# A change to a kernel

A Trainium2 kernel in raw Bass. Each change is traced through the code before it is run; then its result is given, and at the end why.

## The inputs

From the reference program:

~~~python
kernel_name = 'mk_adaln_ffn_d2_seqx_r4_87d449'
~~~

The reference program's inputs, by name, type and shape:

~~~text
x: float32 [64, 64, 1024]
cond_128: float32 [64, 128]
fside_S_0: float32 [64]
L0_cond_weight: float32 [64, 16, 9]
L0_cond_c_weight: float32 [64, 128]
L0_ffn_weight: float32 [1024, 1024]
L1_cond_W0: float32 [128, 128]
L1_cond_b0: float32 [128]
L1_cond_W1: float32 [128, 128]
L1_cond_b1: float32 [128]
L1_cond_W2: float32 [128, 8]
L1_cond_b2: float32 [8]
L1_cond_weight: float32 [8, 64, 64, 1]
L1_cond_bias_k: float32 [8, 64]
L1_ffn_W: float32 [1024, 1024]
L1_ffn_b: float32 [1024]
L1_ffn_A: float32 [1024, 32]
L1_ffn_Bmat: float32 [32, 1024]
L1_ffn_LiMEs: float32 [8, 32]
~~~

## The kernel

This version passes the check below. Parts that the changes do not touch are left out, as marked.

~~~python
from contextlib import ExitStack
import numpy as np
import concourse.bass as bass
from concourse import mybir
F32 = mybir.dt.float32
F16 = mybir.dt.float16
BF16 = mybir.dt.bfloat16
U32 = mybir.dt.uint32
I32 = mybir.dt.int32
ALU = mybir.AluOpType
ACT = mybir.ActivationFunctionType
AX = mybir.AxisListType
P = 128
B, CH, L = 64, 64, 1024
# ... lines 15 to 17 left out
MB = L // PH
MW = MB + 1
NT = B // 2
NL = L // P
HALF = L // 2
NK, HID = 8, 128
R, E = 32, 8
ZR = R + E
NTOK = B * CH
NANCH = NTOK // 2
NJ = NANCH // P
ZW = 64 + ZR
QMAX = 127.0
HALF_BIAS = 1536.0
MAGIC = 12582912.0 + 0x6600
EXPMASK = 0x7F800000
TOP = 13
X_TOP = 14
RING = 6
ORD = 4
KEPT = NT - ORD
SAVED = NT - RING
# ... lines 40 to 45 stand in the diff
SPLIT = 3 + LEAD
PHW = GRP * 2 * MW
BATCHES = ((0, 28), (28, 30), (30, NT))
PACK = {}
PACK_W = 0
for _name, _n in (("condT", B), ("w_ctx", GRP * P), ("fside", GRP), ("mw0", HID), ("mw1", HID), ("mw2", NK), ("mb01", 2), ("mb2", NK),
                  ("w8", NL * E), ("a", NL * R), ("limes", R), ("mixb", CH), ("limes4", 4 * R)):
    PACK[_name] = slice(PACK_W, PACK_W + _n)
    PACK_W += _n
PACK_1 = PACK["w8"].start
def program(nc, x, x_phases, conv_taps, pack, w_nat, w_rows, w_q, mix_w, mix_rows, w_b, b_ffn, out):
    ctx = ExitStack()
    with ctx:
        ctx.enter_context(nc.allow_non_contiguous_dma(reason="small weights"))
        def sb(name, shape, dt):
            return ctx.enter_context(nc.sbuf_tensor(name, shape, dt))
        sems = {}
        def sem(name):
            if name not in sems:
                sems[name] = ctx.enter_context(nc.semaphore(name))
            return sems[name]
# ... lines 67 to 69 left out
        ffn_wT = sb("ffn_wT", [P, 2, NL, L], F16)
        wq_nat = ffn_wT[:, :, :, :].rearrange("p a c l -> p (a c l)").bitcast(F32)
        ring = sb("ring", [P, RING, L], F32)
# ... lines 73 to 76 left out
        wqT = sb("wqT", [P, PH, L], BF16)
        wqT_flat = wqT[:, :, :].rearrange("p a l -> p (a l)").bitcast(F16)
        z_parts = wqT_flat[0:3 * R + 5, 0:NTOK]
        mix_home = sb("mix_home", [P, 4 * L], F32)
# ... lines 81 to 83 left out
        x_in = sb("x_in", [P, 3, L], F32)
# ... lines 85 to 87 left out
        x_part = split_flat[:, 0:2 * L].rearrange("p (a n) -> p a n", a=2)
        yb = sb("yb", [P, 2, 8, MB], F32)
        yv = sb("yv", [P, 8, MB], F32)
        yq_both = sb("yq_both", [P, 2, L], BF16)
        yq = yv[:, :, :].bitcast(F16).rearrange("p s (m w) -> p s m w", w=2)[:, :, :, 0]
        yqT = yq_both[:, :, :].rearrange("p a (s m) -> p a s m", s=PH)
        f_all = sb("f_all", [P, 2 * L + 8], F16)
        f_both = f_all[:, 0:2 * L].rearrange("p (a l) -> p a l", a=2)
        f16 = f_both[:, 0, :]
        abs_junk = f_all[:, L:2 * L].bitcast(BF16)
        phase_junk = f_all[:, L:2 * L + 8].bitcast(BF16)
        x1 = sb("x1", [P, 2, L], F32)
        wst = sb("wst", [P, 2, L], F32)
        wsc_b = sb("wsc_b", [P, L], F32)
        bias_b = sb("bias_b", [P, E], F32)
        x_more = sb("x_more", [P, 2, L], F32)
        row_bias = sb("row_bias", [P, L], F32)
# ... lines 105 to 170 left out
        unscale = sb("unscale", [P, NT], F32)
# ... lines 172 to 174 left out
        b_parts = sb("b_parts", [3 * R + 5, L], F16)
# ... lines 176 to 183 left out
        pair_top = sb("pair_top", [P, PAIRS], F32)
# ... lines 185 to 192 left out
        def bank(n, k=1):
            return ps[:, n * 512:(n + k) * 512]
        ps_conv, ps_mix, ps_tr, ps_small, ps_dense = bank(0, 2), bank(2, 2), bank(4), bank(5), bank(6, 2)
        ps_trh = ps_tr.bitcast(F16)
        ps_g = bank(2, 4)
        ends_dram = nc.dram_tensor("ends_scratch", [3, NT, P], F16, kind="Internal").ap()
        rows_dram = nc.dram_tensor("rows_scratch", [4, L], F16, kind="Internal").ap()
        aggb_dram = nc.dram_tensor("aggb_scratch", [B * CH], F32, kind="Internal").ap()
        x1_dram = nc.dram_tensor("x1_scratch", [NT, P, L], F32, kind="Internal").ap()
        x2_dram = nc.dram_tensor("x2_scratch", [SAVED, P, L], F32, kind="Internal").ap()
        def acc_bank(t, h):
            if t == 0:
                return bank(2 + h)
            return bank(6) if h == 0 and t < NT - 2 else bank(h)
        def agg_bank(j):
            return bank(3 + j % 2)
        def rank_bank(t):
            return bank(7) if t < NT - 4 else ps_tr
        def dense_bank(n, h):
            return bank(6 + h) if n % 2 == 0 else bank(h)
        def delta_bank(n, h):
            return bank(2 + 2 * (n % 2) + h)
        def pair_banks(j):
            return bank(6 + j % 2), bank(0), bank(7 - j % 2)
# ... lines 217 to 231 left out
        def xb(n):
            s = n % NXB
            if s == 0:
                return x_ph[:, 2, 0:L]
            if s < 4:
                return x_in[:, s - 1, :]
            return x1[:, s - 4, :] if s < 6 else wst[:, s - 6, :]
        def t_stage(q, r):
            return x_more[:, r, :] if q % 3 == 0 else stage_b[r] if q == 1 else wst[:, r, :]
        t_homes = (x_ph[:, :, :].rearrange("p s n -> p (s n)")[:, 0:2 * L].bitcast(F16), wqT_flat[:, NTOK:2 * NTOK],
                   mix_flat[:, 0:4 * L], mix_flat[:, 4 * L:8 * L])
# ... lines 243 to 248 left out
        def x_tile(j, i):
            return ring[:, x2_slot(ORD + 2 * j + i), :]
# ... lines 251 to 260 left out
        def _(sp):
            def load_wq(o):
                sp.dma_start(wq_nat[:, o * L:(o + 1) * L], w_q[o * P:(o + 1) * P, :]).then_inc(sem(f"wq_loaded{o}"), 16)
# ... lines 264 to 336 left out
            def fetch_x1(n):
                t = ORDER[n]
# ... lines 339 to 346 left out
                elif n < NXB:
                    sp.wait_ge(sem("t_lo_ready"), 6)
                else:
                    sp.wait_ge(sem(f"xb_moved{n % NXB}"), 32 * (n // NXB))
                sp.wait_ge(sem(f"x1_saved{t % 2}"), 16 * (t // 2 + 1))
                sp.dma_start(xb(n), x1_dram[t]).then_inc(sem(f"xb_moved{n % NXB}"), 16)
            def fetch_x2(n):
                t = ORDER[n]
                if n < RING + ORD:
                    sp.wait_ge(sem("dense_ready"), 2 * (n - RING) + 2)
                else:
                    sp.wait_ge(sem("s_lo_ready"), 2 * ((n - RING - ORD) // 2 + 1))
# ... lines 359 to 416 left out
        def _(pe):
            mm, tr = nc.tensor.matmul, nc.tensor.transpose
            def wq_transposed(o):
# ... lines 420 to 423 left out
                q = wq_nat[:, o * L:(o + 1) * L].bitcast(F16).rearrange("p (m e w) -> p e m w", e=PH, w=2)
                for e in range(PH):
                    last = tr(bank(6 + o % 2).bitcast(F16)[:, e * P:(e + 1) * P], q[:, e, :, 0], identh[:, :])
                last.then_inc(sem("wqT_psum"), 1)
            def wq_scales_out(h):
# ... lines 429 to 433 left out
                for o in range(4 * h, 4 * h + 4):
                    last = mm(ps_mix[:, o * P:(o + 1) * P], wq_scale[:, o:o + 1].to_broadcast([P, P]), ident[:, :], start=True, stop=True)
                last.then_inc(sem("wsc_psum"), 1)
            def agg_weights(j):
# ... lines 438 to 441 left out
                for n in range(4 * j, 4 * j + 4):
                    o = n % 2 * 8 * NT
                    last = mm(agg_bank(n // 2)[:, o:o + 8 * NT], kw[:, n * P:(n + 1) * P], att_sets.rearrange("p t s -> p (t s)"), start=True, stop=True)
                last.then_inc(sem("agg_psum"), 1)
            def split_conv(t):
# ... lines 447 to 451 left out
                lo, hi = slice(0, P // 2), slice(P // 2, P)
                here, there = slice(0, MB), slice(1, MW)
                parts = ((0, 0), (1, 0), (0, 1))
                def part(i, g, o, k, w, view, first=False, last=False):
                    a, n = parts[i]
                    return mm(ps_conv[o, g * 2 * MB:(g + 1) * 2 * MB], conv_h[k, n, g, w.start + o.start:w.start + o.stop], xp[k, a, g, :, view],
                              start=first and i == 0, stop=last and i == 2, skip_group_check=True)
                for g in range(GRP):
                    if g == 2:
                        wait(pe, "f_ready", 2 * t - 4)
                    for i in range(3):
                        part(i, g, lo, slice(0, P), slice(P, 2 * P), here, first=g % 2 == 0)
                        part(i, g, hi, slice(0, P), slice(0, P), there, first=g % 2 == 0)
                for g in range(2):
                    for i in range(3):
                        part(i, g, lo, hi, slice(0, P), there, last=g == 1)
                        part(i, g + 2, lo, lo, slice(0, P), there, last=g == 1)
                        part(i, g, hi, lo, slice(P, 2 * P), here, last=g == 1)
                        last = part(i, g + 2, hi, hi, slice(P, 2 * P), here, last=g == 1)
                last.then_inc(sem("conv_ready"), 1)
            def conv(t):
# ... lines 473 to 475 left out
                lo, hi = slice(0, P // 2), slice(P // 2, P)
                here, there = slice(0, MB), slice(1, MW)
                def part(g, o, k, w, view, first=False, last=False):
                    return mm(ps_conv[o, g * 2 * MB:(g + 1) * 2 * MB], conv_w[k, g, w.start + o.start:w.start + o.stop], xp[k, g, :, view],
                              start=first, stop=last, skip_group_check=True)
                for g in range(GRP):
                    if g == 2 and t > 3:
                        wait(pe, "f_ready", 2 * t - 4)
                    part(g, lo, slice(0, P), slice(P, 2 * P), here, first=g % 2 == 0)
                    part(g, hi, slice(0, P), slice(0, P), there, first=g % 2 == 0)
                for g in range(2):
                    part(g, lo, hi, slice(0, P), there, last=g == 1)
                    part(g + 2, lo, lo, slice(0, P), there, last=g == 1)
                    part(g, hi, lo, slice(P, 2 * P), here, last=g == 1)
                    last = part(g + 2, hi, hi, slice(P, 2 * P), here, last=g == 1)
# ... lines 491 to 493 left out
            def x_total(t):
# ... lines 495 to 498 left out
                mm(ps_small[:, 140:141], ones_b[:, :], top, start=True, stop=True).then_inc(sem("x_total_psum"), 1)
            def batch_total(n):
# ... lines 501 to 504 left out
                mm(ps_small[:, 142:142 + hi - lo], ones_b[:, :], tops, start=True, stop=True).then_inc(sem("total_psum"), 1)
# ... lines 506 to 514 left out
            def mix(t):
# ... lines 516 to 522 left out
                for k in range(NL):
                    for j in range(2):
                        for e in range(2):
                            b, l = slice(e * CH, (e + 1) * CH), k * P + j * 64
                            last = mm(bank(2 + e)[j * 64:(j + 1) * 64, k * CH:(k + 1) * CH], x1[b, t % 2, l:l + 64], mixT[b, t, :],
                                      start=True, stop=True)
                last.then_inc(sem("mix_ready"), 2)
            def int_product(t, h, lo=0, hi=PH):
# ... lines 531 to 540 left out
                for p in range(lo, hi):
                    last = mm(acc_bank(t, h), yqT[:, t % 2, p, :], wqT[:, p, h * HALF:(h + 1) * HALF], start=p == 0, stop=p == PH - 1)
# ... lines 543 to 552 left out
            def z_bias_sums():
                pe.wait_ge(sem("z_w_ready"), 1)
                for n, c in ((0, 0), (1, 64)):
                    for k in range(NL):
                        last = mm(bank(7)[64:ZW, 0:1], z_w[:, k, c:c + ZR], ones16[:, 0:1],
                                  start=n == 0 and k == 0, stop=n == 1 and k == NL - 1)
                last.then_inc(sem("z_col_psum"), 1)
            def rank_pair(t):
# ... lines 561 to 572 left out
                if t < KEPT:
                    for k in range(NL):
                        o = 64 * (k % 2)
                        last = mm(rank[o:o + ZR, 0:2 * P], z_f[:, k, :], x2_sums[:, s:s + 2, k, :],
                                  start=k < 2, stop=k >= NL - 2, skip_group_check=True)
                    last.then_inc(sem("z_psum"), 1)
                    return
                for k in range(NL):
                    mm(rank[0:ZW, 0:2 * P], z_w[:, k, :], x2_cols[:, s:s + 2, 0, k, :], start=k == 0, stop=False, skip_group_check=True)
                for k in range(NL):
                    o = 64 * (k % 2)
                    last = mm(rank[o:o + ZR, 0:2 * P], z_w[:, k, 0:ZR], x2_cols[:, s:s + 2, 1, k, :],
                              start=False, stop=k >= NL - 2, skip_group_check=True)
                last.then_inc(sem("z_psum"), 1)
            anchors = zT.rearrange("p (j a e) -> p j a e", a=P, e=2)
            def logits_out(j):
# ... lines 589 to 593 left out
                return mm(ps_small[:, o:o + 2 * E], anchors[0:ZR, j, :, 1], gate_w[:, :], start=True, stop=True)
            def dense(n, h, lo=0, hi=NL):
# ... lines 596 to 607 left out
                for k in range(lo, hi):
                    for i, (a, w) in enumerate(((0, 0), (0, 1), (1, 0))):
                        last = mm(o, x2_cols[:, x2_slot(n), a, k, :], ffn_wT[:, w, k, h * HALF:(h + 1) * HALF],
# ... lines 611 to 613 left out
            def warm(n):
                for _ in range(n):
                    mm(bank(3), ones_b[:, :], ones_b[:, :].unsqueeze(1).to_broadcast([P, 4, P]), start=True, stop=True)
# ... lines 617 to 619 left out
            for g in range(GRP):
                last = mm(ps_small[:, 128 + g * B:128 + (g + 1) * B], pk[:, PACK["w_ctx"]][:, g * P:(g + 1) * P],
                          pk[:, PACK["condT"]], start=True, stop=True)
            last.then_inc(sem("ctx_psum"), 1)
            mm(bank(2)[:, 0:B], pk[:, PACK["mw0"]], pk[:, PACK["condT"]], start=True, stop=True).then_inc(sem("mlp_psum"), 1)
            warm(2)
            pe.wait_ge(sem("h_act"), 1)
            mm(bank(2)[:, 64:64 + B], pk[:, PACK["mw1"]], h0[:, :], start=True, stop=True).then_inc(sem("mlp_psum"), 1)
            warm(2)
            pe.wait_ge(sem("h_act"), 2)
            mm(bank(2)[0:B, 128:128 + NK], h1[:, :], pk[:, PACK["mw2"]], start=True, stop=True).then_inc(sem("mlp_psum"), 1)
# ... lines 631 to 633 left out
            mm(bank(3)[:, 0:NT], att_rep[:, :, :, :].rearrange("b s k e -> b (s k e)"), pair_of[:, :], start=True, stop=True).then_inc(sem("mlp_psum"), 1)
            tr(bank(2)[0:NK, 192:192 + B], att_n[:, :], ident[0:B, 0:B]).then_inc(sem("mlp_psum"), 1)
# ... lines 636 to 643 left out
            mm(bank(2)[0:B, 256:256 + CH], attT[:, :], pk[0:NK, PACK["mixb"]], start=True, stop=True).then_inc(sem("mlp_psum"), 1)
            tr(bank(2)[0:R, 384:384 + E], pk[0:E, PACK["limes"]], ident[0:E, 0:E]).then_inc(sem("mlp_psum"), 1)
# ... lines 646 to 670 left out
            mm(ps_small[:, 300:309], s_top[:, 0:1].to_broadcast([9, P]), ident[0:9, 0:9], start=True, stop=True).then_inc(sem("s_top_psum"), 1)
# ... lines 672 to 678 left out
            for c in range(3, NT):
# ... lines 680 to 698 left out
                if c == W_BOUND + 1:
                    pe.wait_ge(sem("w_max_ready"), 2)
                    mm(ps_small[:, 300:301], w_top[:, 0:1].to_broadcast([1, P]), ident[0:1, 0:1], start=True, stop=True).then_inc(sem("w_top_psum"), 1)
# ... lines 702 to 750 left out
            mm(ps_small[:, 128:130], g_top[:, 0:1].to_broadcast([2, P]), ident[0:2, 0:2], start=True, stop=True).then_inc(sem("g_top_psum"), 1)
# ... lines 752 to 759 left out
            for i in range(4):
                for k in range(4):
                    q = slice(k * 32, (k + 1) * 32)
                    last = mm(bank(2 + k)[0:R, i * P:(i + 1) * P], limes_n[q, i, :], gateT[q, :], start=True, stop=True)
# ... lines 764 to 767 left out
            def z_top_out():
                pe.wait_ge(sem("z_top_ready"), 1)
                for i in range(2):
                    last = mm(ps_small[:, 128 + i * NT:128 + (i + 1) * NT], z_col4[:, i:i + 1].to_broadcast([NT, P]), ident[0:NT, 0:NT], start=True, stop=True)
                last.then_inc(sem("z_top_psum"), 1)
            def delta(n):
                t = ORDER[n]
                pe.wait_ge(sem("z_parts_ready"), (t // 8 + 1) % 4 + 1)
                if n == 0:
                    pe.wait_ge(sem("b_parts_ready"), 2)
                    pe.wait_ge(sem("b_rows_loaded"), 80)
                    pe.wait_ge(sem("z_rows_loaded"), 80)
                wait(pe, "delta_added", 2 * (n - 1))
                for h in range(2):
                    last = mm(delta_bank(n, h), z_parts[:, t * P:(t + 1) * P], b_parts[:, h * HALF:(h + 1) * HALF], start=True, stop=True)
                last.then_inc(sem("delta_ready"), 1)
            def x2_part(j, i, half):
                return lambda a, k: x_home(j, i)[:, a, (4 * half + k) * P:(4 * half + k + 1) * P]
            def s_part(j, i, s):
                return lambda a, k: s_home(j, i)[:, s, a, k * P:(k + 1) * P]
            def w_part_of(row, col):
# ... lines 789 to 798 stand in the diff
                pe.wait_ge(sem("x_lo_ready"), 2 * j + 2)
                wait(pe, "pair_folded", 7 * (j - 1) + 6 if j else 0)
                if j == 0:
                    pe.wait_ge(sem("folded"), 2 * ORD - 3)
                product(sum_a, x2_part(j, 0, 0), w_part_of(0, 0), True)
                for n in deltas[0]:
                    delta(n)
                pe.wait_ge(sem("s_lo_ready"), 2 * j + 2)
                wait(pe, "pair_folded", 7 * (j - 1) + 4 if j else 0)
                if j == 0:
                    pe.wait_ge(sem("t_lo_ready"), 8)
                    pe.wait_ge(sem("folded"), 2 * ORD - 1)
                product(sum_b, s_part(j, 1, 1), t_part(0, 0), True)
                for n in deltas[1]:
                    delta(n)
                pe.wait_ge(sem("pair_folded"), 7 * j + 1)
                product(sum_a, s_part(j, 0, 0), t_part(1, 1), False)
                for n in deltas[2]:
                    delta(n)
                pe.wait_ge(sem("pair_folded"), 7 * j + 2)
                product(sum_b, s_part(j, 0, 1), w_part_of(1, 1), False)
                for n in deltas[3]:
                    delta(n)
                pe.wait_ge(sem("pair_folded"), 7 * j + 3)
                product(sum_a, s_part(j, 1, 0), t_part(0, 1), False)
                for n in deltas[4]:
                    delta(n)
                if j == 0:
                    z_max_out()
                wait(pe, "pair_folded", 7 * j)
                product(sum_c, x2_part(j, 0, 1), w_part_of(1, 0), True)
                for n in deltas[5]:
                    delta(n)
# ... lines 832 to 846 stand in the diff
            def wq_out(o):
                act.wait_ge(sem("wqT_psum"), o + 1)
                A(wqT[:, :, o * P:(o + 1) * P], bank(6 + o % 2).bitcast(F16).rearrange("p (e c) -> p e c", e=PH),
                  ACT.Copy, bias=-HALF_BIAS).then_inc(sem("wqT_ready"), 1)
            def agg_out(j):
                act.wait_ge(sem("agg_psum"), j // 2 + 1)
                A(mixT[:, :, 16 * j:16 * j + 16].rearrange("p t (n s) -> p t n s", n=2), agg_bank(j).rearrange("p (n t s) -> p t n s", n=2, s=8), ACT.Copy).then_inc(sem("agg_ready"), 1)
            def row_sums(t):
                wait(act, "x1_ready", 2 * t + 2)
                wait(act, "xsum_ready", splits(t + 3 + LEAD))
                A(abs_junk, x1[:, t % 2, :], ACT.Abs, accum_out=t_sum[:, t:t + 1]).then_inc(sem("x1sum_ready"), 1)
            def phase_sums(t):
                act.wait_ge(sem(f"ph_loaded{ph_sem(t)}"), 16 * ph_count(t))
                wait(act, "x1sum_ready", min(t - LEAD - 3, SPLIT))
                wait(act, "xsum_ready", splits(t - 1))
                wait(act, "w_sum_ready", len([s for s in sum_steps if s < t - LEAD]))
# ... lines 863 to 873 left out
            def high(t, h):
# ... lines 875 to 881 left out
                if t < KEPT:
                    A(x2_sums[:, t % RING, :, h * CH:(h + 1) * CH], bank(2 + h).rearrange("p (c t) -> p c t", c=NL),
                      ACT.Copy).then_inc(sem("hi_ready"), 1)
                    return
                A(x2_cols[:, t % RING, 0, :, h * CH:(h + 1) * CH], bank(2 + h).rearrange("p (c t) -> p c t", c=NL),
# ... lines 887 to 917 left out
            def normalized(n):
                t, s = ORDER[n], x2_slot(n)
# ... lines 920 to 925 left out
            def x_high(j):
# ... lines 927 to 933 left out
                if j >= 3:
                    act.wait_ge(sem("prod_ready"), 7 * (j - 2))
                for i, lo in ((1, HALF), (0, 0)):
                    A(x_home(j, i)[:, 0, lo:L], x_tile(j, i)[:, lo:L], ACT.Copy).then_inc(sem("x_hi_ready"), 1)
            def s_high(j):
                wait(act, "prod_ready", 7 * (j - 2) + 5 if j >= 2 else 0)
# ... lines 940 to 948 left out
            def z_bias(k):
# ... lines 950 to 952 left out
                cols = zT[64:ZW, k * 1024:(k + 1) * 1024]
                A(cols, cols, ACT.Copy, scale=z_col[64:ZW, :]).then_inc(sem("z_bias_ready"), 1)
            mb01 = pk[:, PACK["mb01"]]
            act.wait_ge(sem("mlp_psum"), 1)
            A(h0[:, :], bank(2)[:, 0:B], ACT.Gelu, bias=mb01[:, 0:1]).then_inc(sem("h_act"), 1)
            act.wait_ge(sem("mlp_psum"), 2)
            A(h1[:, :], bank(2)[:, 64:64 + B], ACT.Gelu, bias=mb01[:, 1:2]).then_inc(sem("h_act"), 1)
# ... lines 960 to 964 left out
            A(attT[:, :], bank(2)[0:NK, 192:192 + B], ACT.Copy).then_inc(sem("attT_ready"), 1)
# ... lines 966 to 973 left out
            A(gate_w[0:R, E:2 * E], bank(2)[0:R, 384:384 + E], ACT.Copy).then_inc(sem("limesT_ready"), 1)
# ... lines 975 to 977 left out
            A(agg_b[:, :], bank(2)[0:B, 256:256 + CH], ACT.Copy).then_inc(sem("agg_b_ready"), 1)
# ... lines 979 to 982 left out
            A(wsc_b[:, 0:HALF], bank(2), ACT.Copy).then_inc(sem("wsc_ready"), 1)
# ... lines 984 to 988 left out
            for c in range(3, NT):
# ... lines 990 to 1005 left out
                if c == 5:
                    act.wait_ge(sem("z_col_psum"), 1)
                    A(z_col[64:ZW, :], bank(7)[64:ZW, 0:1], ACT.Copy).then_inc(sem("z_col_ready"), 1)
# ... lines 1009 to 1056 left out
            A(gateT, bank(2)[:, 0:P], ACT.Copy).then_inc(sem("gateT_ready"), 1)
            def z_high(i, k):
                act.wait_ge(sem("z_scaled"), i + 1)
                for n in range(2):
                    A(z_parts[n * R:(n + 1) * R, k * 1024:(k + 1) * 1024], zT[0:R, k * 1024:(k + 1) * 1024], ACT.Copy).then_inc(sem("z_high"), 1)
            def store(n, cols=slice(0, L), parts=7):
                if n < ORD:
                    act.wait_ge(sem("folded"), 2 * n + 2)
                else:
                    act.wait_ge(sem("pair_folded"), 7 * ((n - ORD) // 2) + parts)
                act.wait_ge(sem("delta_added"), 2 * n + 2)
                act.dma_start(out_t[ORDER[n]][:, cols], xb(n)[:, cols]).then_inc(sem(f"xb_moved{n % NXB}"), 16)
            x_high(1)
            s_high(1)
            z_high(0, 3)
            normalized(8)
            normalized(9)
            x_high(2)
# ... lines 1075 to 1081 stand in the diff
                    z_high(j // 2 + 1, j // 2)
                if j + 2 < PAIRS:
                    normalized(ORD + 2 * j + 4)
                    normalized(ORD + 2 * j + 5)
                    x_high(j + 2)
                for n in range(stored + due // 2, stored + due):
                    store(n)
# ... lines 1089 to 1099 stand in the diff
            g.memset(ones_b[:, :], 1.0).then_inc(sem("ones_ready"), 1)
            g.memset(ident[:, :], 0.0).then_inc(sem("ident_zero"), 1)
            g.memset(identb[:, :], 0.0).then_inc(sem("ident_zero"), 1)
            g.memset(identh[:, :], 0.0).then_inc(sem("ident_zero"), 1)
            pool.wait_ge(sem("ident_zero"), 3)
            for m in (ident, identb, identh):
                g.affine_select(out=m[:, :], in_=m[:, :], compare_op=ALU.not_equal, fill=1.0, base=0,
                                pattern=[[-1, P]], channel_multiplier=1).then_inc(sem("ident_ready"), 1)
            g.memset(ones16[:, :], 1.0)
            g.memset(z_w[:, :, :], 0.0).then_inc(sem("zeros_ready"), 1)
            def wq_round(o):
                pool.wait_ge(sem("wq_scaled"), 2 * o + 2)
                s = wq_nat[:, o * L:(o + 1) * L]
                g.tensor_scalar(s, s, wq_inv[:, o:o + 1], MAGIC, ALU.mult, ALU.add).then_inc(sem("wq_rounded"), 1)
            for o in range(NL):
                wq_round(o)
            def add_layer0(t, h):
# ... lines 1117 to 1122 left out
                s = slice(h * HALF, (h + 1) * HALF)
                g.tensor_tensor(x1[:, t % 2, s], x_in[:, t % 3, s], f16[:, s], ALU.add).then_inc(sem("x1_ready"), 1)
# ... lines 1125 to 1130 left out
            def t_sums(q, ops=(0, 1, 2, 3)):
                pool.wait_ge(sem("t_scaled"), 2 * q + 2)
                r0, r1 = t_stage(q, 0), t_stage(q, 1)
                lo, hi = slice(0, HALF), slice(HALF, L)
# ... lines 1135 to 1144 left out
            def x_low(j):
                for i, lo in ((1, HALF), (0, 0)):
                    pool.wait_ge(sem("x_hi_ready"), 2 * j + (1 if i else 2))
                    h = x_home(j, i)
                    g.tensor_tensor(h[:, 1, lo:L], x_tile(j, i)[:, lo:L], h[:, 0, lo:L], ALU.subtract).then_inc(sem("x_lo_ready"), 1)
            def s_sums(j):
                pool.wait_ge(sem("x_lo_ready"), 2 * j + 2)
                a, b = x_tile(j, 0), x_tile(j, 1)
                lo, hi = slice(0, HALF), slice(HALF, L)
                for i, (o, x, y, op) in enumerate(((b[:, hi], b[:, lo], b[:, hi], ALU.add), (b[:, lo], a[:, lo], b[:, lo], ALU.subtract),
# ... lines 1155 to 1187 left out
            for j in range(1, PAIRS):
# ... lines 1189 to 1192 left out
        def _(dve):
# ... lines 1194 to 1205 left out
            link(v.tensor_reduce(pair_of[:, :], of_pairs, AX.X, ALU.add))
            link(v.tensor_reduce(half_of[:, :], of_pairs.rearrange("b t e -> b e t"), AX.X, ALU.add))
            link(v.tensor_reduce(set_mask[:, :].rearrange("p (g b) -> p b g", b=2), ident[:, :].rearrange("p (b g c) -> p b g c", b=2, c=CG), AX.X, ALU.add))
            def wq_maxima(o):
                dve.wait_ge(sem(f"wq_loaded{o}"), 16)
                v.tensor_reduce(wq_max[:, o:o + 1], wq_nat[:, o * L:(o + 1) * L], AX.X, ALU.max, apply_absolute_value=True).then_inc(sem("wq_max_ready"), 1)
# ... lines 1212 to 1217 left out
            def channel_bias():
                dve.wait_ge(sem("ctx_psum"), 1)
                link(v.tensor_tensor(ybias[:, :, :, :], ps_small[:, 128:128 + GRP * B].rearrange("p (g t b) -> p t g b", g=GRP, b=2),
                                     pk[:, PACK["fside"]].unsqueeze(1).unsqueeze(3).to_broadcast([P, NT, GRP, 2]), ALU.add))
            def attention_logits():
                dve.wait_ge(sem("mlp_psum"), 3)
                v.tensor_tensor(att[:, :], bank(2)[0:B, 128:128 + NK], pk[0:B, PACK["mb2"]], ALU.add).then_inc(sem("att_logits_ready"), 1)
                dve.wait_ge(sem("att_logits_ready"), 1)
                v.tensor_reduce(att_s[:, 0:1], att[:, :], AX.X, ALU.max, negate=True).then_inc(sem("att_logits_ready"), 1)
            def attention():
                dve.wait_ge(sem("att_exp_ready"), 1)
                link(v.tensor_reduce(att_s[:, 1:2], att_e[:, :], AX.X, ALU.add))
# ... lines 1230 to 1233 left out
            def attention_sets():
                dve.wait_ge(sem("mlp_psum"), 4)
                v.tensor_tensor(att_sets, bank(3)[:, 0:NT].unsqueeze(2).to_broadcast([P, NT, 8]),
                                set_mask[:, :].unsqueeze(1).to_broadcast([P, NT, 8]), ALU.mult).then_inc(sem("att_logits_ready"), 1)
            def small_maxima():
# ... lines 1239 to 1243 left out
                for n, src in zip((0, 1, 2, 3, 4, 5, 7, 8), (pk[:, PACK["w8"]], pk[:, PACK["a"]], pk[0:E, PACK["limes"]], b_flat[:, :], bias_flat[:, :],
                                                             agg_b[:, :], kw_flat[:, :], wq_max[:, :])):
                    v.tensor_reduce(s_max[0:{2: E, 5: B}.get(n, P), n:n + 1], src, AX.X, ALU.max, apply_absolute_value=True).then_inc(sem("s_max_ready"), 1)
            def small_scales():
                dve.wait_ge(sem("s_top_psum"), 2)
                link(v.tensor_scalar(scal[:, 0:1], ps_small[:, 307:308], 1.0, None, ALU.mult))
                link(v.tensor_scalar(f_scal[:, 0:1], ps_small[:, 308:309], 1.01 * L * QMAX, None, ALU.mult))
                link(v.tensor_scalar(s_exp[:, :], ps_small[:, 300:307], 1e-20, None, ALU.max))
                link(v.tensor_scalar(s_exp[:, :].bitcast(U32), s_exp[:, :].bitcast(U32), EXPMASK, None, ALU.bitwise_and))
                v.tensor_scalar(s_up[:, :].bitcast(I32), s_exp[:, :].bitcast(I32), -1.0, float((254 + TOP) << 23), ALU.mult, ALU.add).then_inc(sem("s_scale_ready"), 1)
                v.tensor_scalar(s_down[:, :].bitcast(I32), s_exp[:, :].bitcast(I32), float(-(TOP << 23)), None, ALU.add).then_inc(sem("s_scale_ready"), 1)
# ... lines 1255 to 1265 left out
            def conv_bias(t):
# ... lines 1267 to 1271 left out
                if t < SPLIT:
                    v.tensor_tensor(yb[:, t % 2, :, :], sets, bias, ALU.add).then_inc(sem("yb_ready"), 1)
                else:
                    v.scalar_tensor_tensor(yb[:, t % 2, :, :], sets, x_down[:, t:t + 1], bias, ALU.mult, ALU.add).then_inc(sem("yb_ready"), 1)
# ... lines 1276 to 1289 left out
            def scales(t):
                wait(dve, "max_psum", t + 1)
                v.tensor_scalar(yscale[:, :], ps_small[:, 128:136], 1.0 / QMAX, 1e-30, ALU.mult, ALU.max).then_inc(sem("scale_ready"), 1)
                v.tensor_tensor_reduce(tok_junk[:, :], ps_small[:, 128:136], (set_mask if t < SPLIT else set_mask_s)[:, :], scale=1.0 / QMAX, scalar=0.0,
                                       op0=ALU.mult, op1=ALU.add, accum_out=tok_scale[:, t:t + 1]).then_inc(sem("scale_ready"), 1)
# ... lines 1295 to 1297 left out
            def layer0(t, h):
# ... lines 1299 to 1303 left out
                s = slice(h * HALF, (h + 1) * HALF)
# ... lines 1305 to 1308 left out
            def phase_scale(t):
                dve.wait_ge(sem("x_scale_ready"), 3 * splits(t) - 2)
                link(v.tensor_scalar(x_bound[:, 1:2].bitcast(U32), x_bound[:, 0:1].bitcast(U32), EXPMASK, None, ALU.bitwise_and))
                v.tensor_scalar(x_up[:, t:t + 1].bitcast(I32), x_bound[:, 1:2].bitcast(I32), -1.0, float((254 + X_TOP) << 23), ALU.mult, ALU.add).then_inc(sem("x_scale_ready"), 1)
                v.tensor_scalar(x_down[:, t:t + 1].bitcast(I32), x_bound[:, 1:2].bitcast(I32), float(-(X_TOP << 23)), None, ALU.add).then_inc(sem("x_scale_ready"), 1)
# ... lines 1314 to 1316 left out
            def batch_sums(n):
# ... lines 1318 to 1323 left out
                v.scalar_tensor_tensor(t_sum[:, lo:hi], tok_scale[:, lo:hi], f_scal[:, 0:1], x_sum[:, lo:hi], ALU.mult, ALU.add).then_inc(sem("tile_sum_ready"), 1)
# ... lines 1325 to 1328 left out
            def batch_scale(n):
# ... lines 1330 to 1332 left out
                v.tensor_scalar(t_up[:, lo:hi].bitcast(I32), bound[:, 1, lo:hi].bitcast(I32), -1.0, float((254 + TOP) << 23), ALU.mult, ALU.add).then_inc(sem("t_ready"), 1)
                v.tensor_scalar(t_down[:, lo:hi].bitcast(I32), bound[:, 1, lo:hi].bitcast(I32), float(-(TOP << 23)), None, ALU.add).then_inc(sem("t_ready"), 1)
            def w_abs(k):
                dve.wait_ge(sem(f"w_loaded{k % 2}"), 16 * (k // 2 + 1))
                v.tensor_reduce(w_part[:, k:k + 1], wst[:, k % 2, :], AX.X, ALU.add, apply_absolute_value=True).then_inc(sem("w_abs_ready"), 1)
# ... lines 1338 to 1341 left out
            def low(t, h):
# ... lines 1343 to 1346 left out
                cols = slice(h * CH, (h + 1) * CH)
                v.scalar_tensor_tensor(x2_cols[:, t % RING, 1, :, cols], bank(2 + h).rearrange("p (k t) -> p k t", k=NL),
                                       t_up[:, t:t + 1], x2_cols[:, t % RING, 0, :, cols],
                                       ALU.mult, ALU.subtract).then_inc(sem("lo_ready"), 1)
            def rank_out(t):
                if t < KEPT:
                    dve.wait_ge(sem("z_psum"), t // 2 + 1)
                    dve.wait_ge(sem("z_bias_ready"), t // 8 + 1)
                    cols = slice(t * P, (t + 2) * P)
                    link(v.tensor_tensor(z_lo[:, :], rank_bank(t)[64:ZW, 0:2 * P], zT[64:ZW, cols], ALU.add))
                    v.tensor_tensor(zT[0:ZR, cols], rank_bank(t)[0:ZR, 0:2 * P], z_lo[:, :], ALU.add).then_inc(sem("z_ready"), 2)
                    return
                for i in range(2):
# ... lines 1360 to 1363 left out
                    cols = slice((t + i) * P, (t + i + 1) * P)
                    link(v.scalar_tensor_tensor(z_lo[:, 0:P], rank_bank(t)[64:ZW, i * P:(i + 1) * P], t_down[64:ZW, t + i:t + i + 1], zT[64:ZW, cols],
                                           ALU.mult, ALU.add))
                    v.scalar_tensor_tensor(zT[0:ZR, cols], rank_bank(t)[0:ZR, i * P:(i + 1) * P], t_down[0:ZR, t + i:t + i + 1],
                                           z_lo[:, 0:P], ALU.mult, ALU.add).then_inc(sem("z_ready"), 1)
# ... lines 1369 to 1371 left out
            def pair_scales():
                each = t_down[:, 0:KEPT].rearrange("p (j e) -> p j e", e=2)
                link(v.tensor_tensor(pair_top[:, :], each[:, :, 0], each[:, :, 1], ALU.max))
                link(v.tensor_scalar(pair_down[:, :].rearrange("p (j e) -> p j e", e=2), pair_top[:, :].unsqueeze(2).to_broadcast([P, PAIRS, 2]),
                                     2.0, None, ALU.mult))
                link(v.tensor_scalar(unscale[:, 0:KEPT], pair_down[:, :], w_down[:, 0:1], None, ALU.mult))
                v.tensor_scalar(pair_inv[:, :].bitcast(I32), pair_down[:, :].bitcast(I32), -1.0, float(254 << 23), ALU.mult, ALU.add).then_inc(sem("pair_inv_ready"), 1)
# ... lines 1379 to 1384 left out
            def fold(n, h):
                dve.wait_ge(sem("dense_ready"), 2 * n + h + 1)
                dve.wait_ge(sem(f"xb_moved{n}"), 16)
                t = ORDER[n]
                buf = xb(n)[:, h * HALF:(h + 1) * HALF]
                v.scalar_tensor_tensor(buf, dense_bank(n, h), unscale[:, t:t + 1], buf, ALU.mult, ALU.add).then_inc(sem("folded"), 1)
# ... lines 1391 to 1425 left out
            v.tensor_copy(wsc_b[:, HALF:L], bank(3)).then_inc(sem("wsc_ready"), 1)
            layer0(0, 1)
            small_scales()
            for c in range(3, NT):
# ... lines 1430 to 1452 left out
                if c == W_BOUND + 1:
# ... lines 1454 to 1456 left out
                    v.tensor_scalar(w_up[:, :].bitcast(I32), w_exp[:, :].bitcast(I32), -1.0, float((253 + TOP) << 23), ALU.mult, ALU.add).then_inc(sem("w_scale_ready"), 1)
                    v.tensor_scalar(w_down[:, :].bitcast(I32), w_exp[:, :].bitcast(I32), float(-((TOP - 1) << 23)), None, ALU.add).then_inc(sem("w_scale_ready"), 1)
# ... lines 1459 to 1508 left out
            link(v.tensor_scalar(unscale[:, KEPT:NT], t_down[:, KEPT:NT], w_down[:, 0:1], None, ALU.mult))
# ... lines 1510 to 1519 left out
            link(v.tensor_tensor(h_log, h_log, bias_b[:, 0:E].unsqueeze(1).to_broadcast([P, NJ, E]), ALU.add))
# ... lines 1521 to 1531 left out
            link(v.tensor_tensor(lg, h_log, d_log, ALU.add))
# ... lines 1533 to 1535 left out
            link(v.tensor_reduce(gsm[:, 1, :], ex, AX.X, ALU.add))
# ... lines 1537 to 1543 left out
            link(v.tensor_scalar(flat(mk), flat(mk), 1.0, None, ALU.add))
            link(v.reciprocal(flat(mk), flat(mk)))
            link(v.tensor_tensor(wt, pr, mk, ALU.mult))
            link(v.tensor_reduce(gsm[:, 3, :], wt, AX.X, ALU.add))
            link(v.tensor_scalar(gsm[:, 4, :], gsm[:, 3, :], 1e-9, None, ALU.add))
# ... lines 1549 to 1558 left out
                v.tensor_reduce(z_max[:, 8 * k:8 * k + 8], zT[0:R, k * 1024:(k + 1) * 1024].rearrange("p (t c) -> p t c", c=P),
                                AX.X, ALU.max, apply_absolute_value=True).then_inc(sem("z_max_ready"), 1)
            def ends():
                dve.wait_ge(sem("agg_b_loaded"), 32)
                v.tensor_scalar(row_ends[:, 0, :], mixb_row[:, :], z_col4[:, 3:4], None, ALU.mult).then_inc(sem("row_ends_ready"), 1)
                v.tensor_scalar(row_ends[:, 2, :], z_col4[:, 2:3].to_broadcast([NT, P]), s_down[0:NT, 4:5], None, ALU.mult).then_inc(sem("row_ends_ready"), 1)
                dve.wait_ge(sem("row_ends_ready"), 2)
                v.scalar_tensor_tensor(row_ends[:, 1, :], mixb_row[:, :], z_col4[:, 3:4], row_ends[:, 0, :], ALU.mult, ALU.subtract).then_inc(sem("row_ends_ready"), 1)
            def z_scale(k):
                zk = zT[0:R, k * 1024:(k + 1) * 1024].rearrange("p (t c) -> p t c", c=P)
                v.tensor_tensor(zk, zk, z_up[0:R, 8 * k:8 * k + 8].unsqueeze(2).to_broadcast([R, 8, P]), ALU.mult).then_inc(sem("z_scaled"), 1)
            def z_low(i, k):
                dve.wait_ge(sem("z_high"), 2 * i + 2)
                s = slice(k * 1024, (k + 1) * 1024)
                v.tensor_tensor(z_parts[2 * R:3 * R, s], zT[0:R, s], z_parts[0:R, s], ALU.subtract).then_inc(sem("z_parts_ready"), 1)
            def add_delta(n, folds):
                dve.wait_ge(sem("delta_ready"), n + 1)
                if n < ORD:
                    dve.wait_ge(sem("folded"), 2 * n + 2)
                wait(dve, "pair_folded", folds)
                t = ORDER[n]
                for h in range(2):
                    buf = xb(n)[:, h * HALF:(h + 1) * HALF]
                    v.scalar_tensor_tensor(buf, delta_bank(n, h), unscale_d[:, t:t + 1], buf, ALU.mult, ALU.add).then_inc(sem("delta_added"), 1)
            def pair_fold(j, i, after=0, deltas=0):
                a, b, c = pair_banks(j)
                n1, n2 = ORD + 2 * j, ORD + 2 * j + 1
                src, n, h = ((a, n1, 0), (b, n2, 1), (a, n1, 1), (b, n1, 1), (a, n2, 1), (c, n1, 0), (a, n2, 0))[i]
                dve.wait_ge(sem("prod_ready"), 7 * j + i + 1)
                dve.wait_ge(sem(f"xb_moved{n % NXB}"), 32 * (n // NXB) + 16)
                if after:
                    dve.wait_ge(sem("pair_folded"), 7 * j + after)
                wait(dve, "delta_added", deltas)
                t = ORDER[n]
                buf = xb(n)[:, h * HALF:(h + 1) * HALF]
                v.scalar_tensor_tensor(buf, src, unscale[:, t:t + 1], buf, ALU.mult, ALU.add).then_inc(sem("pair_folded"), 1)
            fold(3, 0)
            z_product(3)
            z_maxima(0, 3)
            z_product(0)
            pair_fold(0, 0)
            z_maxima(1, 0)
            z_product(1)
            pair_fold(0, 1)
            z_maxima(2, 1)
            z_product(2)
            pair_fold(0, 2)
            z_maxima(3, 2)
            pair_fold(0, 3, after=3)
            fold(3, 1)
            pair_fold(0, 4, after=2)
# ... lines 1610 to 1614 left out
            link(v.tensor_scalar(z_col4[:, 2:3].bitcast(I32), z_col4[:, 0:1].bitcast(I32), -1.0, float(254 << 23), ALU.mult, ALU.add))
            v.tensor_scalar(z_col4[:, 1:2], z_col4[:, 2:3], z_unit[0:NT, 0:1], None, ALU.mult).then_inc(sem("z_top_ready"), 1)
            link(v.tensor_scalar(z_col4[:, 3:4], z_col4[:, 2:3], w_down[0:NT, 0:1], None, ALU.mult))
            pair_fold(0, 5, after=1)
            dve.wait_ge(sem("z_top_psum"), 2)
            link(v.tensor_scalar(z_both[:, :, :].rearrange("p a t -> p (a t)"), ps_small[:, 128:128 + 2 * NT], 1.0, None, ALU.mult))
            z_scale(3)
            ends()
            pair_fold(0, 6)
            z_low(0, 3)
            pair_fold(1, 0)
            pair_fold(1, 1)
            pair_fold(1, 2)
            add_delta(0, 7)
            pair_fold(1, 3, after=3)
            add_delta(1, 7)
            pair_fold(1, 4, after=2)
            add_delta(2, 7)
            z_scale(0)
            pair_fold(1, 5, after=1)
# ... lines 1635 to 1650 stand in the diff
                pair_fold(j, 5, after=1)
                if j in (2, 4):
# ... lines 1653 to 1669 stand in the diff
    from concourse import mybir as _mybir
    from concourse.bass_utils import run_bass_kernel_spmd as _run
    f = {name: _np.ascontiguousarray(a) for name, a in inputs.items()}
    xs = f["x"].reshape(NT, 2, GRP, CG, MB, PH).transpose(0, 5, 3, 2, 1, 4)
    phases = _np.zeros((NT, PH, CG, GRP, 2, MW), _np.float32)
    phases[:, 0:4, :, 0:2, :, 0:MB] = xs[:, 0:4, :, 0:2]
    phases[:, 4:8, :, 0:2, :, 1:MW] = xs[:, 4:8, :, 0:2]
    phases[:, 4:8, :, 2:4, :, 0:MB] = xs[:, 0:4, :, 2:4]
    phases[:, 0:4, :, 2:4, :, 1:MW] = xs[:, 4:8, :, 2:4]
    wc = f["L0_cond_weight"].reshape(GRP, CG, CG, TAPS)[:, :, :, ::-1].transpose(2, 0, 3, 1)
    taps = _np.zeros((PH, CG, GRP, 16, CG), _np.float32)
    for p in range(PH):
        v = (p + 4) % PH
        taps[p, :, 0:2, v:v + TAPS] = wc[:, 0:2]
        taps[v, :, 2:4, v:v + TAPS] = wc[:, 2:4]
# ... lines 1685 to 1712 left out
    args.append(nc.dram_tensor("out", (B, CH, L), F32, kind="ExternalOutput").ap())
# ... lines 1714 to 1716 left out
~~~

## The check

Each version is built for the chip and then run in the instruction-level simulator with its race detector on. The run must end, and the outputs must be finite and agree with the reference within bounds. A version can fail by a data race, a semaphore race, a deadlock, NaN or inf, wrong values, a read of memory that it has not written, or a refusal by the build. The simulator fills memory that was never written with NaN and refuses most reads of bytes that still belong to an earlier tile.

## Change 1, to the kernel above

~~~diff
--- before.py
+++ after.py
@@ -40,6 +40,7 @@
 ORDER = tuple(range(KEPT, NT)) + tuple(range(SAVED, KEPT)) + tuple(range(SAVED))
 NXB = 8
 PAIRS = KEPT // 2
+THREES = 8
 W_ABS, W_BOUND, W_SUMS, W_SPLIT, W_TURN = 3, 12, 13, 14, 27
 T_SCALE, T_SUMS = 29, 30
 LEAD = 3
@@ -789,10 +790,10 @@
                 return lambda w, k: ffn_wT[:, w, 4 * row + k, col * HALF:(col + 1) * HALF]
             def t_part(r, col):
                 return lambda w, k: t_home(k)[:, w, r, col * HALF:(col + 1) * HALF]
-            def product(b, left, right, fresh):
+            def product(b, left, right, fresh, cols=slice(0, HALF)):
                 for k in range(4):
                     for i, (a, w) in enumerate(((0, 0), (0, 1), (1, 0))):
-                        last = mm(b, left(a, k), right(w, k), start=fresh and k == 0 and i == 0, stop=k == 3 and i == 2, skip_group_check=True)
+                        last = mm(b[:, cols], left(a, k), right(w, k)[:, cols], start=fresh and k == 0 and i == 0, stop=k == 3 and i == 2, skip_group_check=True)
                 last.then_inc(sem("prod_ready"), 1)
             def pair(j, deltas):
                 sum_a, sum_b, sum_c = pair_banks(j)
@@ -832,15 +833,19 @@
                 if j == 0:
                     z_top_out()
                 pe.wait_ge(sem("pair_folded"), 7 * j + 5)
-                product(sum_a, x2_part(j, 1, 1), t_part(1, 0), False)
+                if j < PAIRS - 1:
+                    product(sum_a, x2_part(j, 1, 1), t_part(1, 0), False)
+                else:
+                    product(sum_a, x2_part(j, 1, 1), t_part(1, 0), False, slice(0, HALF // 2))
+                    product(sum_a, x2_part(j, 1, 1), t_part(1, 0), False, slice(HALF // 2, HALF))
             pair(0, ((), (), (), (), (), ()))
             pair(1, ((), (), (0,), (1,), (2,), (3,)))
-            for j in range(2, PAIRS - 3):
+            for j in range(2, THREES):
                 pair(j, ((2 * j,), (2 * j + 1,), (), (), (), ()))
-            for j in range(PAIRS - 3, PAIRS - 1):
-                n = 2 * (PAIRS - 3) + 3 * (j - PAIRS + 3)
+            for j in range(THREES, PAIRS - 1):
+                n = 2 * THREES + 3 * (j - THREES)
                 pair(j, ((n,), (n + 1,), (n + 2,), (), (), ()))
-            pair(PAIRS - 1, ((), (NT - 4,), (), (NT - 3,), (NT - 2,), (NT - 1,)))
+            pair(PAIRS - 1, ((NT - 1,), (), (), (), (), ()))
         @block.scalar
         def _(act):
             A = nc.scalar.activation
@@ -1075,7 +1080,7 @@
             s_high(2)
             stored = 0
             for j in range(1, PAIRS):
-                due = (4, 2, 2, 2, 2, 2, 2, 2, 2, 2, 3, 3, 2)[j - 1]
+                due = (4, 2, 2, 2, 2, 2, 2, 2, 2, 3, 3, 2, 2)[j - 1]
                 for n in range(stored, stored + due // 2):
                     store(n)
                 if j in (1, 3, 5):
@@ -1089,11 +1094,13 @@
                 stored += due
                 if j + 2 < PAIRS:
                     s_high(j + 2)
+            store(NT - 2, slice(HALF, L), 4)
             store(NT - 1, slice(HALF, L), 5)
-            store(NT - 2, parts=6)
-            store(NT - 1, slice(0, HALF))
+            store(NT - 2, slice(0, HALF), 6)
+            store(NT - 1, slice(0, HALF // 2), 7)
+            store(NT - 1, slice(HALF // 2, HALF), 8)
             for s in range(NXB):
-                act.wait_ge(sem(f"xb_moved{s}"), 32 * len(range(s, NT, NXB)) + (16 if s == (NT - 1) % NXB else 0))
+                act.wait_ge(sem(f"xb_moved{s}"), 32 * len(range(s, NT, NXB)) + {(NT - 2) % NXB: 16, (NT - 1) % NXB: 32}.get(s, 0))
         @block.gpsimd
         def _(pool):
             g = nc.gpsimd
@@ -1635,16 +1642,17 @@
             add_delta(3, 7)
             pair_fold(1, 6)
             for j in range(2, PAIRS - 1):
-                late = j >= PAIRS - 3
-                n = 2 * min(j, PAIRS - 3) + 3 * max(j - PAIRS + 3, 0)
+                late = j >= THREES
+                n = 2 * min(j, THREES) + 3 * max(j - THREES, 0)
+                own = n + 2 >= ORD + 2 * j
                 pair_fold(j, 0)
-                add_delta(n, 7 * j)
-                pair_fold(j, 1)
-                add_delta(n + 1, 7 * j)
-                pair_fold(j, 2)
+                add_delta(n, 7 * j + (1 if own else 0))
+                pair_fold(j, 1, deltas=2 * n + 2 if own else 0)
+                add_delta(n + 1, 7 * j + (2 if own else 0))
+                pair_fold(j, 2, deltas=2 * n + 4 if own else 0)
                 if late:
-                    add_delta(n + 2, 7 * j)
-                pair_fold(j, 3, after=3)
+                    add_delta(n + 2, 7 * j + (3 if own else 0))
+                pair_fold(j, 3, after=3, deltas=2 * n + 6 if own else 0)
                 if j in (2, 4, 6):
                     z_low(j // 2, j // 2 - 1)
                 pair_fold(j, 4, after=2)
@@ -1653,17 +1661,18 @@
                     z_scale(j // 2)
                 pair_fold(j, 6)
             j = PAIRS - 1
-            pair_fold(j, 0)
-            pair_fold(j, 1)
-            add_delta(NT - 4, 7 * j)
+            pair_fold(j, 0, deltas=2 * NT - 2)
+            add_delta(NT - 1, 7 * j)
+            pair_fold(j, 1, deltas=2 * NT)
             pair_fold(j, 2)
             pair_fold(j, 3, after=3)
-            add_delta(NT - 3, 7 * j)
             pair_fold(j, 4, after=2)
-            add_delta(NT - 2, 7 * j + 4)
-            pair_fold(j, 5, after=1, deltas=2 * NT - 2)
-            add_delta(NT - 1, 7 * j + 5)
-            pair_fold(j, 6, deltas=2 * NT)
+            pair_fold(j, 5, after=1)
+            for q in range(2):
+                dve.wait_ge(sem("prod_ready"), 7 * j + 7 + q)
+                cols, t = slice(q * (HALF // 2), (q + 1) * (HALF // 2)), ORDER[NT - 1]
+                buf = xb(NT - 1)[:, cols]
+                v.scalar_tensor_tensor(buf, pair_banks(j)[0][:, cols], unscale[:, t:t + 1], buf, ALU.mult, ALU.add).then_inc(sem("pair_folded"), 1)
 def kernel(**inputs):
     import numpy as _np
     import concourse.bacc as _bacc
~~~

### Trace

1. The hunks in order.
 - Constant `THREES = 8`.
 - `product` takes `cols` and slices the PSUM bank and right operand.
 - The last product of `pair(PAIRS - 1)` becomes two column halves in `sum_a`, with two `prod_ready` increments.
 - The `delta` schedule on PE moves: three per pair from pair 8, and only delta 31 in pair 13.
 - ACT: the `due` tuple, the tail stores and the final `xb_moved` waits.
 - DVE: the `add_delta` schedule in pairs 2 to 12, with new `folds` and `deltas` counts.
 - DVE: the tail of pair 13, whose fold 6 becomes two quarter folds on `pair_banks(j)[0]`.

2. Constants: NT = 32, ORD = 4, KEPT = 28, RING = 6, PAIRS = 14, NXB = 8, HALF = 512. Deltas on PE: pair 1 gives 0 to 3. Pairs 2 to 7 give 4 to 15. Pair 8 starts at n = 16, pair 9 at 19, pair 10 at 22, pair 11 at 25, pair 12 at 28 (28, 29, 30). Pair 13 gives 31. DVE uses `n = 2 * min(j, THREES) + 3 * max(j - THREES, 0)`, the same numbers. The two orders agree, and each delta occurs once.

3. Can the deltas deadlock? `delta(n)` waits `delta_added` >= 2(n-1), so that delta n-2 has been added. In pair 12 delta 30 needs 58, that is, delta 28 added. `add_delta(28, 85)` comes after fold 0 of pair 12, which needs only product 1 of that pair. Delta 31 in pair 13 needs 60, delta 29, added after fold 1 of pair 12. Delta 31 follows product 1 of pair 13, and DVE runs fold 0 and then `add_delta(31)`. No cycle is seen.

4. Same-buffer order on DVE. `own` is `n + 2 >= ORD + 2 * j`: j = 9 gives 21 >= 22, false; j = 10 gives 24 >= 24, true; 11 and 12 are true. At j = 10, `add_delta(24, 73)` follows the folds of tile 24 that precede it (0 and 2), and fold 3, which writes tile 24 again, waits `deltas=2*22+6 = 50`, which is delta 24 done. At j = 12, fold 1 waits 58 and fold 2 waits 60. These read-after-write pairs on one engine are covered.

5. Who orders `add_delta` after the load of its buffer? `add_delta` waits `delta_ready`, `folded` (n < 4) and `pair_folded`. It has no `xb_moved` wait. The load wait sits in `pair_fold`: `dve.wait_ge(sem(f"xb_moved{n % NXB}"), 32 * (n // NXB) + 16)`.
 - n = 24 (pair 10): fold 0 waited on slot 0. Covered.
 - n = 26 and 27 (pair 11): fold 0 waited for 26, fold 1 for 27. Covered.
 - n = 28 and 29 (pair 12): folds 0 and 1. Covered.
 - n = 30 (pair 12): the folds of pair 12 touch tiles 28 and 29 only, slots 4 and 5. Tile 30 is slot 6, whose load is counted by `xb_moved6` >= 112. The first DVE wait on that is fold 0 of pair 13, which comes later.
 - n = 31 (pair 13): `pair_fold(j, 0, deltas=2 * NT - 2)` waits for n1 = 30. Slot 7 is first waited for in fold 1, after `add_delta(NT - 1, 7 * j)`.

6. Could another semaphore carry that order? The delta product on PE reads `z_parts` and `b_parts`, not `xb`. `pair_folded` is DVE's own count. The SP wait printed in `fetch_x1`, `32 * (n // NXB)` = 96, precedes the load's issue and not its completion. By the Trainium skill's page on DMA, two DMAs on one queue are not ordered in completion; only the full semaphore count tells. So the DMA write of `xb(30)` and DVE's read-modify-write are unordered, and likewise `xb(31)`. In time the load of 30, which follows store 22 (issued in ACT's j = 10 trip), may well be done by then, but nothing printed enforces it.

7. The split last product. `sum_a` for j = 13 is `bank(6 + 13 % 2)` = bank(7). PE runs 12 matmuls into bank(7) columns 0 to 255, increments `prod_ready` to 7*13+7 = 98, then without any wait runs 12 more into bank(7) columns 256 to 511, ending at 99. DVE's q = 0 waits `prod_ready` >= 98 and reads `pair_banks(j)[0][:, 0:256]`, bank(7). Does disjointness of columns help? The Trainium skill's PSUM page says a collision goes by bank and 32-partition quadrant: a TensorE write with a VectorE read of one bank raises `PSUM_COLLISION`, disjoint columns included. Both cover all 128 partitions. Nothing holds PE's second half until q = 0 finishes, and nothing holds q = 0 until 99. Unless DVE is late on earlier folds, the two overlap; the order is absent on every schedule.

8. Accumulation in the split: `start=fresh and ...` is False for both halves, so no bits are cleared; bank(7) columns were all written by product 1 of the pair, so both halves add. The sliced `right(w, k)[:, cols]` is [128, 256] against `b[:, cols]` of 256 columns. Legal shapes, right sums.

9. Stores. `due` totals 4 + 8*2 + 3 + 3 + 2 + 2 = 30, so trips store 0 to 29, and the tail stores 30 and 31. In trip 11 store 25 needs `delta_added` 52, made in DVE's pair 11, before `s_high(13)`, which is needed only by pair 13. In trip 10 store 22 needs 46, made in pair 10, before `s_high(12)`. No cycle.
 Tail: tile 30 high half is finished by fold 3, count 4. Tile 31 high half by fold 4, count 5. Tile 30 low half by fold 5, count 6. Quarters at 7 and 8. All match.

10. Final waits: slot 6 has 4 loads and 3 + 2 stores, 9*16 = 144 = 128 + 16. Slot 7 has 4 loads and 3 + 3 stores, 160 = 128 + 32. They agree.

11. Weighing. Counts, sums, store ranges and deadlock all close. Two kinds of fault stay: deltas 30 and 31 are added into buffers whose load DVE has not waited for, and bank(7) is read by DVE while PE may still write it. The first is met earlier in program order; both are unordered accesses to one memory. The forecast is a data race, with the PSUM bank conflict in the last pair as a second instance.

Verdict before the run: it fails with a data race (chance of passing: 6 in 100).

### Result

The version failed with a data race.

~~~text
RaceCondition: Single-core race (core 0)
READ(wst) without proper synchronization with prior op WRITE(wst) that updates xb_moved6 to 112, but this READ only waited on xb_moved6 >= 80. The prior op is SDMA packets on HWDGE queue of SP (qSPDynamicHW) engines 0,1,2,3,4,5,6,7,8,9,10,11,12,13,14,15 (#245 on engine 0).
Prior Instruction I-563 :  SP DMACopy wait:S[x1_saved0]>=208 out=[dt.float32@wst_set:[[2048, 128], [1, 1024]]] in=[dt.float32@x1_scratch_set+3145728:[[1024, 128], [1, 1024]]] queue=qSPDynamicHW mode=Copy oob_is_err=True cce_op=AluOpType.bypass single_packet=False ant_dge_precooked=True  update:S[xb_moved6]+=16
Current Instruction I-10366 : DVE TensorScalarPtr wait:S[pair_folded]>=87 out=[dt.float32@wst_set:[[2048, 128], [1, 512]]] in=[dt.float32@ps_set+1024:[[4096, 128], [1, 512]], dt.float32@z_both_set+24:[[64, 128], [1, 1]], dt.float32@wst_set:[[2048, 128], [1, 512]]] op0=AluOpType.mult reverse0=False op1=AluOpType.add reverse1=False apply_transpose=False is_tensor_scalar_addr=False is_scalar_tensor_tensor=True is_tensor_tensor_scan=False negate_second_output=False  update:S[delta_added]++1
~~~

## Trying a fix

Step 5 found it: "I-10366" is the first half of `add_delta(30, 87)`, DVE had counted slot 6 only to 80 (tile 22), and load "I-563" brings 112. `add_delta` must wait for its own load, which mends delta 31 too. Step 7's bank(7) overlap needs an order as well.

~~~diff
--- before.py
+++ after.py
@@ -838,4 +838,5 @@
                 else:
                     product(sum_a, x2_part(j, 1, 1), t_part(1, 0), False, slice(0, HALF // 2))
+                    pe.wait_ge(sem("pair_folded"), 7 * j + 7)
                     product(sum_a, x2_part(j, 1, 1), t_part(1, 0), False, slice(HALF // 2, HALF))
             pair(0, ((), (), (), (), (), ()))
@@ -1580,4 +1581,5 @@
                 v.tensor_tensor(z_parts[2 * R:3 * R, s], zT[0:R, s], z_parts[0:R, s], ALU.subtract).then_inc(sem("z_parts_ready"), 1)
             def add_delta(n, folds):
+                dve.wait_ge(sem(f"xb_moved{n % NXB}"), 32 * (n // NXB) + 16)
                 dve.wait_ge(sem("delta_ready"), n + 1)
                 if n < ORD:
~~~

Loads 30 and 31 follow stores 22 and 23, whose deltas belong to pair 10, so the earlier waits should close no cycle. The PE wait for 98 is met by the first quarter fold, which needs only `prod_ready` 98; the second fold still waits for 99. Both quarter folds, stores and the delta schedule stay. The left-out SP order is the main remaining risk, with any fault that the first one hid. Chance of passing: 88 in 100.

The patched version passed the check.

The run confirms that both waits build and finish without deadlock; the patched version was not run on a chip. The wait in `add_delta` cures the reported race. The PE wait orders bank(7) and gives up overlap between the first quarter fold and the second half of the last product. No run tested that line alone, so whether the check would have refused the kernel without it is unproven.

## Why change 1 failed

The deciding rule is on the Trainium skill's DMA page: only the full semaphore count shows that data has landed. `add_delta` had no load wait of its own. In the first kernel `add_delta(NT - 2, 7 * j + 4)` and `add_delta(NT - 1, 7 * j + 5)` ran in pair 13 after folds 0 and 1, whose load waits covered them.

On a chip the add could read old bytes, or the load could overwrite its result; how likely was not run.

The trace in hindsight. The forecast of a data race was right. Steps 5 and 6 decided it: the first found that no earlier wait on DVE covers the load of tile 30, and the second ruled out another carrier. Tile 31 had the same missing wait, but the failing run stopped before it.

Step 7's second fault, bank(7) read by DVE while PE may write its other columns, was not reported by any run. It rests on the bank rule that step 7 cites.

To carry over. When an access to a DMA-filled ring slot is moved earlier, find before it a wait for the full count of that slot's current load, either on the same engine or on another engine whose later signal this engine waits for. Here that wait lived in a neighbouring helper which the moved call used to follow.
